# A change to a kernel

A Trainium2 kernel in raw Bass. Each change is traced through the code before it is run; then its result is given, and at the end why.

## The inputs

The reference program's inputs, by name, type and shape:

~~~text
x: float32 [4096, 64]
adj: int32 [4096, 4096]
L0_gnn_W: float32 [64, 64]
L0_gnn_a: float32 [128, 1]
L1_gnn_weight_w: float32 [64, 64]
L1_gnn_weight_a: float32 [128, 1]
L1_gnn_bias: float32 [64]
L2_gnn_W: float32 [64, 64]
L2_gnn_a: float32 [128, 1]
L3_gnn_W: float32 [64, 64]
L3_gnn_a: float32 [128, 1]
~~~

## The kernel

This version passes the check below. Parts that the changes do not touch are left out, as marked.

~~~python
from contextlib import ExitStack
import numpy as np
import concourse.bass as bass
from concourse import mybir
ALU = mybir.AluOpType
ACT = mybir.ActivationFunctionType
AX = mybir.AxisListType.X
F32 = mybir.dt.float32
F16 = mybir.dt.float16
BF16 = mybir.dt.bfloat16
I32 = mybir.dt.int32
P = 128
N = 4096
F = 64
TILES = N // P
LAYERS = 4
# ... lines 17 to 22 left out
BITS = 16
WORDS = N // BITS
WORDS_C = P // BITS
TCOL = F
SCOL = F + 1
WX = F + 2
UNIT = 64
UNITS = [24, 11, 9, 8, 7, 7, 6, 6] + [5] * 4 + [4] * 12 + [3] * 8
ROOM = [96] + [16] * 19 + [8] * 12
_UBASE = [sum(UNITS[:k]) for k in range(TILES + 1)]
OFFSET = [_UBASE[k] * UNIT % P for k in range(TILES)]
FIRST = [_UBASE[k] * UNIT // P for k in range(TILES + 1)]
CHUNKS = [-(-(OFFSET[k] + UNITS[k] * UNIT) // P) for k in range(TILES)]
PLACE = [sum(CHUNKS[:k]) for k in range(TILES + 1)]
NCH = FIRST[TILES]
assert _UBASE[TILES] * UNIT % P == 0
MAXC = max(CHUNKS)
MAXR = max(ROOM)
# ... lines 41 to 46 stand in the diff
TURN_OF = [TILE_AT.index(k) for k in range(TILES)]
CHUNK_AT = [c for k0, n in BATCHES for c in range(FIRST[k0], FIRST[k0 + n])]
CHUNK0 = [sum(FIRST[k0 + n] - FIRST[k0] for k0, n in BATCHES[:b]) for b in range(len(BATCHES) + 1)]
BATCH_OF_CHUNK = {c: b for b, (k0, n) in enumerate(BATCHES) for c in range(FIRST[k0], FIRST[k0 + n])}
BMAX = 4
PART = 16
PART_ROOM = 24
# ... lines 54 to 60 stand in the diff
GATHER_START = 2
GATHER_SHARE = 3
GROUP = 4
GROUPS = TILES // GROUP
PAIRS = GROUP // 2
SEG = 4
SEGS = []
for _k in range(TILES):
    for _c in range(0, CHUNKS[_k], SEG):
        SEGS.append((_k, _c, min(SEG, CHUNKS[_k] - _c)))
# ... lines 71 to 80 left out
def tile_of(stage, i):
    k = i - LAG[stage]
    return k if 0 <= k < TILES else None
def segs(k):
    return () if k is None else range(SEG0[k], SEG0[k] + SEGN[k])
# ... lines 86 to 92 stand in the diff
    total = FIRST[k0 + n] - FIRST[k0]
    return [(c, min(per, total - c)) for c in range(0, total, per)]
PIECE0 = [sum(len(pieces(j)) for j in range(b)) for b in range(len(BATCHES) + 1)]
def gat_kernel(nc, x_in, adj, adj_t, weights, bias, consts, out):
    with ExitStack() as ctx:
        def sb(name, shape, dt):
            return ctx.enter_context(nc.sbuf_tensor(name, shape, dt))
        def bank(name):
            return ctx.enter_context(nc.psum_tensor(name, [P, 512], F32))
        def sem(name):
            return ctx.enter_context(nc.semaphore(name))
        table = [nc.dram_tensor(f"table{l}", [N, WX], F32, kind="Internal").ap() for l in range(LAYERS)]
# ... lines 105 to 111 stand in the diff
        ones_b = sb("ones_b", [P, P], BF16)
        found = sb("found", [P, 2, LANES * PART_ROOM], F32)
        fix_f = sb("fix_f", [3, TILES * (WORDS_C + 1)], F32)
        fix = sb("fix", [3, TILES * (WORDS_C + 1)], BF16)
        ident_b = sb("ident_b", [P, P], BF16)
        slot_row = sb("slot_row", [P, MAXC * P], F16)
        bit_mask = sb("bit_mask", [P, BITS], I32)
        wx = sb("wx", [2 * F, LAYERS, WX], F32)
        wt = sb("wt", [F, 2, F], F32)
        wx_pair = sb("wx_pair", [2 * F, LAYERS, 2, WX], F32)
        bias_sb = sb("bias_sb", [P, F], F32)
        x = sb("x", [P, TILES, F], F32)
        wh = sb("wh", [P, TILES, WX], F32)
# ... lines 125 to 127 left out
        sum_wh = sb("sum_wh", [P, F], F32)
        arena = sb("arena", [P, 4, N], I32)
        masks = arena[:, 3, :].bitcast(BF16).rearrange("p (b n) -> p b n", b=2)
        key = sb("key", [P, 2, BMAX, WORDS], F32)
# ... lines 132 to 157 stand in the diff
        score = arena[:, 0:2, :].bitcast(F32).rearrange("p a n -> p (a n)")[:, 0:RING * SEG * P].rearrange(
            "p (r n) -> p r n", r=RING)
        slots_t = arena[:, 2, :].bitcast(F32).rearrange("p (r n) -> p r n", r=TRING)
        dense_t = sb("dense_t", [P, SEG * P], F32)
# ... lines 162 to 179 left out
        off_ps = banks[2]
        list_ps = [banks[3], banks[4]]
# ... lines 182 to 195 left out
        codes_read = sem("codes_read")
        nbr_made = sem("nbr_made")
        cast_made = sem("cast_made")
        deg_made = sem("deg_made")
        off_made = sem("off_made")
        slots_made = sem("slots_made")
        list_made = sem("list_made")
        list_read = sem("list_read")
        word_made = sem("word_made")
        word_turned = sem("word_turned")
        col_made = sem("col_made")
        col_used = sem("col_used")
        starts_made = sem("starts_made")
        ends_made = sem("ends_made")
        penalty_made = sem("penalty_made")
        index_made = sem("index_made")
        over_made = sem("over_made")
        over_summed = sem("over_summed")
        flag_made = sem("flag_made")
        x_made = sem("x_made")
        xt_made = sem("xt_made")
        xt_copied = sem("xt_copied")
# ... lines 218 to 223 stand in the diff
        sum_copied = sem("sum_copied")
        score_made = sem("score_made")
        slope_made = sem("slope_made")
        sloped = sem("sloped")
# ... lines 228 to 252 left out
        d_var = sem("d_var")
        d_ln = sem("d_ln")
        d_rstd = sem("d_rstd")
        d_x = sem("d_x")
# ... lines 257 to 263 stand in the diff
        def _(sp):
            sp.dma_start(wx[0:F, :, :], weights).then_inc(loaded, 16)
            sp.dma_start(wx[F:2 * F, :, :], weights).then_inc(loaded, 16)
            sp.dma_start(packed[:, :], consts["packed"]).then_inc(loaded, 16)
            sp.dma_start(fix_f[:, :], consts["fix"]).then_inc(loaded, 16)
            sp.dma_start(bit_mask[:, :], consts["bit_mask"]).then_inc(loaded, 16)
            for t, k in enumerate(TILE_AT):
                if t >= 3:
                    sp.wait_ge(mask_made, t - 2)
                sp.dma_start(arena[:, t % 3, :], adj_t[k]).then_inc(adj_loaded[t % 3], 16)
                if t == 0:
                    sp.dma_start(x[:, :, :], x_in).then_inc(x_loaded, 16)
                    sp.dma_start(slot_row[:, :], consts["slot_row"]).then_inc(slots_loaded, 16)
                    sp.dma_start(bias_sb[:, :], bias.rearrange("(o f) -> o f", o=1).broadcast_to([P, F])).then_inc(
                        slots_loaded, 16)
            sp.wait_ge(flag_made, 1)
            over_flag = sp.value_load(flag[0:1, 0:1], min_val=0, max_val=1)
            with sp.If(over_flag == 0):
                for l in range(LAYERS):
                    for g in range(GROUPS):
# ... lines 284 to 297 stand in the diff
                        sp.wait_ge(d_x, l * TILES + k + 1)
                        sp.dma_start(arena[:, 0, :], adj[bass.ts(k, P), :]).then_inc(d_adj, 16)
                sp.wait_ge(d_x, LAYERS * TILES + 1)
                sp.dma_start(out, x[:, :, :]).then_inc(stored, 16)
                sp.wait_ge(stored, 16)
                sp.wait_ge(written, 16)
        @block.gpsimd
        def _(pool):
            def columns(b):
                k0, n = BATCHES[b]
# ... lines 308 to 323 stand in the diff
                for at in range(started[0], min(started[0] + count, CHUNK0[made])):
                    c = CHUNK_AT[at]
                    b = BATCH_OF_CHUNK[c]
                    if at == CHUNK0[b]:
                        pool.wait_ge(index_made, b + 1)
                    gather(0, TILES_OF_CHUNK[c][0], c)
# ... lines 330 to 332 left out
            for b in range(len(BATCHES)):
                if b == GATHER_START:
                    pool.wait_ge(written, 16)
# ... lines 336 to 340 left out
                        gather_some(GATHER_SHARE, b - 1)
            gather_some(NCH, len(BATCHES) - 1)
            gather_some(NCH, len(BATCHES))
            pool.wait_ge(flag_made, 1)
# ... lines 345 to 354 stand in the diff
        @block.tensor
        def _(pe):
            def turn_rows(n, g, bank_free, free):
                if free >= 1:
                    pe.wait_ge(bank_free, free)
                for j in range(PAIRS):
                    k, at = g * GROUP + 2 * j, (n % 2 * PAIRS + j) * P
                    t = nc.tensor.transpose(xt_ps[:, at:at + P],
                                            x[:, k:k + 2, :].rearrange("p k f -> p (k f)"), ident[:, :])
                t.then_inc(xt_made, 1)
            def project_rows(n, l, dst=wh_ps):
# ... lines 366 to 368 left out
                for j in range(PAIRS):
                    t = nc.tensor.matmul(dst[:, 2 * j * WX:2 * (j + 1) * WX], xt[:, n % 2, j * P:(j + 1) * P],
# ... lines 371 to 378 left out
            for l in range(LAYERS):
# ... lines 380 to 385 left out
            pe.wait_ge(wx_copied, LAYERS)
            pe.wait_ge(cast_made, 1)
            def pack(t):
                pe.wait_ge(mask_made, t + 1)
                if t >= CODE_BANKS:
                    pe.wait_ge(codes_read, t - CODE_BANKS + 1)
                codes = codes_ps[t % CODE_BANKS]
                w = WORDS_C + 1
                nc.tensor.matmul(codes[:, 0:TILES * w], ones_b[0:3, :], fix[:, :], start=True, stop=False)
                for c in range(TILES):
                    ins = nc.tensor.matmul(codes[:, c * w:(c + 1) * w], masks[:, t % 2, c * P:(c + 1) * P],
# ... lines 397 to 405 stand in the diff
                pe.wait_ge(slots_made, b + 1)
                pe.wait_ge(nbr_made, b + 1)
                for j, (c0, nb) in enumerate(pieces(b)):
                    q = PIECE0[b] + j
                    if q >= 2:
                        pe.wait_ge(list_read, q - 1)
                    for c in range(c0, c0 + nb):
                        tiles = TILES_OF_CHUNK[FIRST[k0] + c]
                        for k in tiles:
                            at = (PLACE[k] - PLACE[k0] + FIRST[k0] + c - FIRST[k]) * P
# ... lines 416 to 422 stand in the diff
                    for t in range(TURN0[b], TURN0[b + 1]):
                        pack(t)
                        if 1 <= t <= GROUPS // 2:
                            project_rows(2 * t - 2, 0)
# ... lines 427 to 436 left out
            nc.tensor.matmul(off_ps[:, 0:1], ones[:, :], over_sum[:, :], start=True, stop=True).then_inc(over_summed, 1)
# ... lines 438 to 440 left out
            with pe.If(over_flag == 0):
                def spread(l, q):
                    k, c0, m = SEGS[q]
                    n = l * NSEG + q
                    pe.wait_ge(gathered[k], 16 * OWN[k] * (l + 1))
# ... lines 446 to 448 left out
                    c1 = FIRST[k] + c0
                    at = (PLACE[k] + c0) * P
                    nc.tensor.matmul(bank[:, 0:m * P], ident_b[:, :], penalty[:, at:at + m * P],
                                     start=True, stop=False)
                    for c in range(m):
                        t = nc.tensor.matmul(bank[:, c * P:(c + 1) * P],
                                             tcol_wide(xg[:, c1 + c, TCOL:TCOL + 1]), ident[:, :],
                                             start=False, stop=(c == m - 1))
                    t.then_inc(score_made, 1)
                def turn(l, q):
                    k, c0, m = SEGS[q]
# ... lines 460 to 467 left out
                def aggregate(l, q):
                    k, c0, m = SEGS[q]
# ... lines 470 to 529 left out
        def _(sc):
            def copy_wh(n, g, src=wh_ps):
                sc.wait_ge(wh_made, n + 1)
                nc.scalar.copy(wh[:, g * GROUP:(g + 1) * GROUP, :],
                               src[:, 0:GROUP * WX].rearrange("p (j f) -> p j f", j=GROUP)).then_inc(wh_copied, 1)
            def copy_xt(n, made):
                sc.wait_ge(xt_made, made)
                if n >= 2:
                    sc.wait_ge(wh_made, n - 1)
                nc.scalar.activation(xt[:, n % 2, :], xt_ps[:, n % 2 * PAIRS * P:(n % 2 + 1) * PAIRS * P], ACT.Copy,
                                     accum_out=xsum[:, n % GROUPS:n % GROUPS + 1]).then_inc(xt_copied, 1)
            def estimate_rstd(h, n, scale, asked, logged, answered, count):
                sc.wait_ge(asked, count)
                nc.scalar.activation(rstd[:, h, 0:n], var[:, h, 0:n], ACT.Ln, scale=scale).then_inc(logged, 1)
                sc.wait_ge(logged, count)
                nc.scalar.activation(rstd[:, h, 0:n], rstd[:, h, 0:n], ACT.Exp, scale=-0.5).then_inc(answered, 1)
            nc.scalar.preload_act_table_set("natural_log_exp_and_others")
            for l in range(LAYERS):
                sc.wait_ge(wt_done, l + 1)
                if l >= 1:
                    sc.wait_ge(wa_done, l)
                nc.scalar.copy(wt[:, :, :], xt_ps[0:F, 0:F].unsqueeze(1).broadcast_to([F, 2, F])).then_inc(wt_copied, 1)
            def make_mask(t):
                sc.wait_ge(adj_loaded[t % 3], 16 * (t // 3 + 1))
                if t >= 2:
                    sc.wait_ge(codes_made, t - 1)
                nc.scalar.activation(masks[:, t % 2, :], arena[:, t % 3, :], ACT.Sign, bias=half[:, :]).then_inc(mask_made, 1)
            for t in range(TILES):
                make_mask(t)
                if 2 <= t <= GROUPS // 2 + 1:
                    copy_wh(2 * t - 4, 2 * t - 4)
                    copy_wh(2 * t - 3, 2 * t - 3)
                if 1 <= t <= GROUPS // 2:
                    copy_xt(2 * t - 2, 2 * t)
# ... lines 564 to 570 stand in the diff
                def slope(l, q):
                    k, c0, m = SEGS[q]
                    n = l * NSEG + q
                    sc.wait_ge(score_made, n + 1)
                    if n >= RING:
                        sc.wait_ge(turned, n - RING + 1)
                    if k % GROUP == 0 and c0 == 0:
                        sc.wait_ge(slope_made, l * GROUPS + k // GROUP + 1)
                    nc.scalar.activation(score[:, n % RING, 0:m * P], score_ps[n % len(score_ps)][:, 0:m * P], ACT.Relu,
                                         bias=sloped_own[:, k:k + 1], scale=ALPHA[l] - 1.0).then_inc(sloped, 1)
                def exponentials(l, q):
                    k, c0, m = SEGS[q]
                    n = l * NSEG + q
                    sc.wait_ge(max_made, l * TILES + k + 1)
# ... lines 585 to 587 left out
                def copy_turned(l, q):
                    k, c0, m = SEGS[q]
                    n = l * NSEG + q
                    sc.wait_ge(turned, n + 1)
                    if n >= TRING:
                        sc.wait_ge(aggregated, n - TRING + 1)
                    nc.scalar.copy(slots_t[:, n % TRING, 0:m * P], turned_ps[n % 2][:, 0:m * P]).then_inc(turned_copied, 1)
                def elu_part(l, g):
                    sc.wait_ge(agg_read, l * GROUPS + g + 1)
                    nc.scalar.activation(elow[:, g % 2, :, :], num[:, g % 2, :, :], ACT.Exp).then_inc(elow_made, 1)
                for l in range(LAYERS):
                    for i in range(ROUNDS):
# ... lines 600 to 602 left out
                        if g is not None and l < LAYERS - 1:
                            copy_wh((l + 1) * GROUPS + g, g)
                        g = group_of("copy_x", i)
                        if g is not None and l < LAYERS - 1:
# ... lines 607 to 617 left out
            with sc.Else():
                e = 0
                for l in range(LAYERS):
# ... lines 621 to 623 left out
                    for k in range(TILES):
                        n = l * TILES + k
                        sc.wait_ge(d_trow, n + 1)
# ... lines 627 to 629 left out
                    sc.wait_ge(d_trow_copied, (l + 1) * TILES)
                    sc.wait_ge(d_slope, l + 1)
                    with sc.Fori(0, TILES) as k:
                        sc.wait_ge(d_x, l * TILES + k + 1)
                        nc.scalar.activation(z, arena[:, 3, :].bitcast(F32), ACT.Identity,
                                             bias=sloped_own[:, bass.ds(k, 1)], scale=ALPHA[l]).then_inc(d_z, 1)
                        sc.wait_ge(d_max, l * TILES + k + 1)
                        nc.scalar.activation(z, arena[:, 1, :].bitcast(F32), ACT.Exp, bias=neg_max[:, 0:1],
                                             accum_out=seg_sum[:, 0:1]).then_inc(d_exp, 1)
                        for c4 in range(TILES // 4):
                            sc.wait_ge(d_turned, (l * TILES + k) * (TILES // 4) + c4 + 1)
                            nc.scalar.copy(dense_t[:, :], turned_ps[0][:, :]).then_inc(d_turned_copied, 1)
                        sc.wait_ge(d_low, l * TILES + k + 1)
# ... lines 643 to 645 left out
        def _(v):
            steps = [0]
            def link(ins):
                steps[0] += 1
                ins.then_inc(dve, 1)
                v.wait_ge(dve, steps[0])
# ... lines 652 to 657 left out
            for dst, src in [(packer, packer_f), (fix, fix_f), (ones_b, ones), (before, before_f), (ident_b, ident)]:
                t = nc.vector.tensor_copy(dst[:, :], src[:, :])
# ... lines 660 to 664 left out
            for l in range(LAYERS):
# ... lines 666 to 671 left out
            lane = [(dve, 0)] * max(BMAX, LANES)
            counts = {}
            def ready(j=None):
                for at in set(lane if j is None else [lane[j]]):
                    if at[1] > 0:
                        v.wait_ge(*at)
            def done(ins, j=None, signal=None):
                signal = signal or dve
                if signal is dve:
                    steps[0] += 1
                    count = steps[0]
                else:
                    count = counts[signal] = counts.get(signal, 0) + 1
                ins.then_inc(signal, 1)
                for t in range(len(lane)) if j is None else [j]:
                    lane[t] = (signal, count)
            def sum_columns(l):
                v.wait_ge(xt_copied, (l + 1) * GROUPS)
                nc.vector.tensor_reduce(x_total[:, :], xsum[:, :], AX, ALU.add).then_inc(total_made, 1)
            def first_round(k, j, room):
                v.wait_ge(codes_made, TURN_OF[k] + 1)
                both = codes_ps[TURN_OF[k] % CODE_BANKS][:, 0:TILES * (WORDS_C + 1)].rearrange("p (c w) -> p c w", w=WORDS_C + 1)
                parts = SPLIT if room > PART else 1
                each = room // parts
# ... lines 696 to 703 stand in the diff
                        done(nc.vector.match_replace(
                            out=key[:, 0, j + t, 0:WORDS // parts].rearrange("p (c w) -> p c w", w=WORDS_C),
                            in_to_replace=top[:, j * room + t * each:j * room + t * each + 8],
                            in_values=both[:, t::parts, 0:WORDS_C], imm_value=0.0), j + t,
                            codes_read if t == parts - 1 else None)
            def top_rounds(n, room, dst, buf, width, first=0):
                cur = 0
                for r in range(first, room // 8):
                    for j in range(n):
                        at = j * room + 8 * r
                        ready(j)
                        done(nc.vector.max(out=dst[:, at:at + 8], in_=buf(cur, j)), j)
                    if r < room // 8 - 1:
                        for j in range(n):
                            at = j * room + 8 * r
                            ready(j)
                            done(nc.vector.match_replace(out=buf(1 - cur, j), in_to_replace=dst[:, at:at + 8],
                                                         in_values=buf(cur, j), imm_value=0.0), j)
                        cur = 1 - cur
            def slot_rows(b):
                k0, n = BATCHES[b]
                total = (PLACE[k0 + n] - PLACE[k0]) * P
# ... lines 726 to 754 stand in the diff
                                             bit_mask[:, :].unsqueeze(1).broadcast_to(wide), ALU.bitwise_and))
                if b >= 1:
# ... lines 757 to 768 stand in the diff
                done(nc.vector.scalar_tensor_tensor(out=cand[:, 0, 0:places * BITS], in0=bitv[:, 0:places * BITS],
                                                    scalar=0.0, in1=colv[:, 0:places * BITS], op0=ALU.is_gt,
                                                    op1=ALU.mult), None, col_used)
                if room > PART:
                    w = PART * BITS
                    parts = room // PART
                    top_rounds(parts, PART_ROOM, found[:, 0, :], lambda cur, j: cand[:, cur, j * w:(j + 1) * w], w)
                    ready()
                    top_rounds(1, room, nbr, lambda cur, j: found[:, cur, 0:parts * PART_ROOM], parts * PART_ROOM)
                    ready()
                    done(nc.vector.tensor_scalar(found[:, 0, 0:room], nbr[:, 0:room], 0.0, None, ALU.is_gt))
                    ready()
                    done(nc.vector.tensor_reduce(limits[:, 0, k0:k0 + 1], found[:, 0, 0:room], AX, ALU.add))
                else:
                    w = room * BITS
                    top_rounds(n, room, nbr, lambda cur, j: cand[:, cur, j * w:(j + 1) * w], w)
                ready()
                done(nc.vector.tensor_scalar(lists_h[:, :, 0:room], nbr[:, 0:places].rearrange("p (t r) -> p t r", r=room),
                                             float(-1 - CENTER), None, ALU.add), None, nbr_made)
            def pick_neighbours(b):
                k0, n = BATCHES[b]
                room = ROOM[k0]
                v.wait_ge(slots_made, b + 1)
                nc.vector.tensor_scalar(penalty[:, PLACE[k0] * P:PLACE[k0 + n] * P],
                                        inrow[:, 0:(PLACE[k0 + n] - PLACE[k0]) * P], 1.0, -MASKED,
                                        ALU.subtract, ALU.mult).then_inc(penalty_made, 1)
                for i, (c0, nb) in enumerate(pieces(b)):
                    q = PIECE0[b] + i
                    h = q % 2
                    c1 = FIRST[k0] + c0
                    v.wait_ge(list_made, q + 1)
                    lists = list_ps[h][:, 0:nb * (room + 1)].rearrange("p (c r) -> p c r", r=room + 1)
                    shape = [P, nb, room]
                    pk = pick[:, h, 0:nb * room].rearrange("p (c r) -> p c r", r=room)
                    rk = rank[:, h, 0:nb]
                    link(nc.vector.tensor_tensor(rk, slot_col[:, c1:c1 + nb], lists[:, :, room], ALU.subtract))
                    link(nc.vector.tensor_tensor(pk, room_row[:, 0:room].unsqueeze(1).broadcast_to(shape),
                                                 rk.unsqueeze(2).broadcast_to(shape), ALU.is_equal))
                    nc.vector.tensor_tensor(pk, pk, lists[:, :, 0:room], ALU.mult).then_inc(list_read, 1)
                    v.wait_ge(list_read, q + 1)
                    link(nc.vector.tensor_reduce(picked[:, h, 0:nb], pk, AX, ALU.add))
                    link(nc.vector.tensor_scalar(picked[:, h, 0:nb], picked[:, h, 0:nb], -float(CENTER), CENTER - 1.0,
                                                 ALU.max, ALU.min))
                    t = nc.vector.tensor_scalar(index[:, c1:c1 + nb], picked[:, h, 0:nb], float(CENTER), None, ALU.add)
                t.then_inc(index_made, 1)
            for b, (k0, n) in enumerate(BATCHES):
                for k in range(k0, k0 + n):
                    first_round(k, k - k0, ROOM[k0])
                list_neighbours(b)
            pick_neighbours(len(BATCHES) - 1)
            sum_columns(0)
            ready()
# ... lines 821 to 826 stand in the diff
            nc.vector.tensor_scalar(flag[0:1, 0:1], off_ps[0:1, 0:1], 0.0, None, ALU.is_gt).then_inc(flag_made, 1)
            v.wait_ge(flag_made, 1)
            over_flag = v.value_load(flag[0:1, 0:1], min_val=0, max_val=1)
            def center(link, h, n, asked):
                wide = [P, n, F]
                y, st, sq = res[:, h, 0:n, :], stat[:, h, 0:n], num[:, h, 0:n, :]
                link(nc.vector.tensor_reduce(st, y, AX, ALU.add))
                link(nc.vector.tensor_scalar(st, st, -1.0 / F, None, ALU.mult))
                link(nc.vector.tensor_tensor(y, y, st.unsqueeze(2).broadcast_to(wide), ALU.add))
                link(nc.vector.tensor_tensor(sq, y, y, ALU.mult))
                link(nc.vector.tensor_reduce(st, sq, AX, ALU.add))
                nc.vector.tensor_scalar(var[:, h, 0:n], st, 1.0 / F, EPS, ALU.mult, ALU.add).then_inc(asked, 1)
            def scale_rows(link, h, n, xs, answered, count, last):
                y, st, r, va = res[:, h, 0:n, :], stat[:, h, 0:n], rstd[:, h, 0:n], var[:, h, 0:n]
                v.wait_ge(answered, count)
                link(nc.vector.tensor_tensor(st, r, r, ALU.mult))
                link(nc.vector.tensor_tensor(st, st, va, ALU.mult))
                link(nc.vector.tensor_scalar(st, st, -0.5, 1.5, ALU.mult, ALU.add))
                link(nc.vector.tensor_tensor(st, st, r, ALU.mult))
                last(nc.vector.tensor_tensor(xs, y, st.unsqueeze(2).broadcast_to([P, n, F]), ALU.mult))
            with v.If(over_flag == 0):
                def slope(l, g):
                    k = g * GROUP
                    nc.vector.tensor_scalar(sloped_own[:, k:k + GROUP], wh[:, k:k + GROUP, SCOL], ALPHA[l] - 1.0, None,
                                            ALU.mult).then_inc(slope_made, 1)
                def mask_scores(l, k):
                    for q in segs(k):
                        _, c0, m = SEGS[q]
# ... lines 855 to 857 left out
                        nc.vector.tensor_tensor_reduce(out=y, in0=score_ps[n % len(score_ps)][:, 0:m * P], in1=y, scale=1.0,
                                                       scalar=MASKED, op0=ALU.add, op1=ALU.max,
# ... lines 860 to 866 left out
                    nc.vector.tensor_scalar(neg_max[:, k:k + 1], rm, FLOOR, -1.0, ALU.max, ALU.mult).then_inc(max_made, 1)
                def combine(l, g):
                    k0, h = g * GROUP, g % 2
# ... lines 870 to 889 left out
                    if ELU[l]:
                        nc.vector.scalar_tensor_tensor(out=res[:, h, :, :], in0=y, scalar=0.0, in1=xs,
                                                       op0=ALU.max, op1=ALU.add).then_inc(res_made, 1)
                    else:
                        nc.vector.tensor_tensor(res[:, h, :, :], y, xs, ALU.add).then_inc(res_made, 1)
                def norm_stats(l, g):
# ... lines 896 to 908 left out
                    nc.vector.tensor_scalar(var[:, h, :], mean_var[:, h, :, 1], -0.5, -0.5 * EPS, ALU.mult,
                                            ALU.add).then_inc(var_made, 1)
                    nc.vector.tensor_tensor(y, y, mean_var[:, h, :, 0].unsqueeze(2).broadcast_to([P, GROUP, F]),
                                            ALU.subtract).then_inc(centered, 1)
                def norm_rows(l, g):
# ... lines 914 to 920 left out
                    nc.vector.tensor_tensor(x[:, g * GROUP:(g + 1) * GROUP, :], res[:, h, :, :],
                                            st.unsqueeze(2).broadcast_to([P, GROUP, F]), ALU.mult).then_inc(x_made, 1)
                for l in range(LAYERS):
                    for i in range(ROUNDS):
# ... lines 925 to 928 left out
                        if i == 0:
# ... lines 930 to 932 left out
                            nc.vector.tensor_scalar(sum_wh[:, :], wh_ps[:, 0:F], 1.0 / N, None,
                                                    ALU.mult).then_inc(sum_copied, 1)
# ... lines 935 to 954 left out
            with v.Else():
                nc.vector.memset(stat[:, 0, 0:1], 0.0).then_inc(d_x, 1)
                v.wait_ge(d_x, 1)
                for l in range(LAYERS):
# ... lines 959 to 962 left out
                    nc.vector.tensor_scalar(sloped_own[:, :], wh[:, :, SCOL], ALPHA[l], None, ALU.mult).then_inc(d_slope, 1)
# ... lines 964 to 967 left out
                    with v.Fori(0, TILES) as k:
# ... lines 969 to 974 left out
                        dlink(nc.vector.tensor_scalar(pen, adj_sb, 0, MASKED, ALU.is_le, ALU.mult))
                        v.wait_ge(d_z, l * TILES + k + 1)
                        dlink(nc.vector.scalar_tensor_tensor(out=z, in0=trow, scalar=own[:, bass.ds(k, 1)], in1=z,
                                                             op0=ALU.add, op1=ALU.max))
                        dlink(nc.vector.tensor_tensor(pen, pen, z, ALU.add))
                        dlink(nc.vector.tensor_reduce(row_max[:, 0:1], pen, AX, ALU.max))
                        nc.vector.tensor_scalar(neg_max[:, 0:1], row_max[:, 0:1], -1.0, None, ALU.mult).then_inc(d_max, 1)
                        v.wait_ge(d_agg, l * TILES + k + 1)
                        dlink(nc.vector.reciprocal(den[:, 0:1], seg_sum[:, 0:1]))
                        dlink(nc.vector.tensor_scalar(num[:, 0, 0, :], agg_ps[0][:, 0:F], den[:, 0:1], None, ALU.mult))
                        xs = x[:, bass.ds(k, 1), :]
                        if l == BIAS_LAYER:
                            dlink(nc.vector.tensor_tensor(num[:, 0, 0, :], num[:, 0, 0, :], bias_sb[:, :], ALU.add))
                        nc.vector.tensor_scalar(low[:, 0, 0, :], num[:, 0, 0, :], 0.0, None, ALU.min).then_inc(d_low, 1)
                        if ELU[l]:
                            dlink(nc.vector.scalar_tensor_tensor(out=res[:, 0, 0:1, :], in0=num[:, 0, 0:1, :], scalar=0.0, in1=xs,
                                                                 op0=ALU.max, op1=ALU.add))
                            v.wait_ge(d_elow, l * TILES + k + 1)
                            dlink(nc.vector.scalar_tensor_tensor(out=res[:, 0, 0:1, :], in0=elow[:, 0, 0:1, :], scalar=-1.0,
                                                                 in1=res[:, 0, 0:1, :], op0=ALU.add, op1=ALU.add))
                        else:
                            dlink(nc.vector.tensor_tensor(res[:, 0, 0:1, :], num[:, 0, 0:1, :], xs, ALU.add))
                            v.wait_ge(d_elow, l * TILES + k + 1)
                        def last(ins):
                            ins.then_inc(d_x, 1)
                            v.wait_ge(d_x, l * TILES + k + 2)
                        center(dlink, 0, 1, d_var)
                        scale_rows(dlink, 0, 1, xs, d_rstd, l * TILES + k + 1, last)
                        while n[0] < per:
                            dlink(nc.vector.tensor_copy(stat[:, 0, 0:1], den[:, 0:1]))
# ... lines 1005 to 1023 stand in the diff
        "slot_row": rows(np.arange(MAXC * P)).astype(np.float16),
        "bit_mask": rows(WORDS << np.arange(BITS)).astype(np.int32),
    }
def kernel(x, adj, L0_gnn_W, L0_gnn_a, L1_gnn_weight_w, L1_gnn_weight_a, L1_gnn_bias,
# ... lines 1028 to 1033 left out
    adj_t = adj.reshape(TILES, P, TILES, P).transpose(0, 3, 2, 1).reshape(TILES, P, N)
    layers = [(L0_gnn_W, L0_gnn_a), (L1_gnn_weight_w, L1_gnn_weight_a), (L2_gnn_W, L2_gnn_a), (L3_gnn_W, L3_gnn_a)]
    weights = _np.stack([_np.concatenate([_np.asarray(w), _np.asarray(a).reshape(2, F).T], axis=1) for w, a in layers],
                        axis=1)
    feeds = {"x": _np.asarray(x).reshape(TILES, P, F).transpose(1, 0, 2), "adj": adj, "adj_t": adj_t,
# ... lines 1039 to 1050 left out
    return _np.asarray(out_x).reshape(P, TILES, F).transpose(1, 0, 2).reshape(N, F)
~~~

## The check

Each version is built for the chip and then run in the instruction-level simulator with its race detector on. The run must end, and the outputs must be finite and agree with the reference within bounds. A version can fail by a data race, a semaphore race, a deadlock, NaN or inf, wrong values, a read of memory that it has not written, or a refusal by the build. The simulator fills memory that was never written with NaN and refuses most reads of bytes that still belong to an earlier tile.

## Change 1, to the kernel above

~~~diff
--- before.py
+++ after.py
@@ -41,6 +41,13 @@
 TILES_OF_CHUNK = [[k for k in range(TILES) if FIRST[k] <= c < FIRST[k] + CHUNKS[k]] for c in range(NCH)]
 OWN = [sum(1 for t in TILES_OF_CHUNK if t[0] == k) for k in range(TILES)]
 CENTER = N // 2
+LOW_GROUPS = 5
+LOW = LOW_GROUPS * 4
+PARTED = 8
+SURE = [7, 2, 1, 1, 1, 0, 1, 1]
+SURE_CHUNKS = [[FIRST[k] + (OFFSET[k] > 0) + i for i in range(SURE[k])] for k in range(PARTED)]
+SURE_SLOTS = [(SURE[k] + (OFFSET[k] > 0)) * P - OFFSET[k] if SURE[k] else 0 for k in range(PARTED)]
+EARLY = [c for chunks in SURE_CHUNKS for c in chunks]
 BATCHES = [(0, 1), (20, 4), (24, 4), (1, 3), (4, 4), (8, 4), (12, 4), (16, 4), (28, 2), (30, 2)]
 TURN0 = [sum(n for _, n in BATCHES[:b]) for b in range(len(BATCHES) + 1)]
 TILE_AT = [k for k0, n in BATCHES for k in range(k0, k0 + n)]
@@ -54,7 +61,7 @@
 LANES = max(ROOM) // PART
 SPLIT = 2
 for _k, _n in BATCHES:
-    assert len(set(ROOM[_k:_k + _n])) == 1 and OFFSET[_k] == 0
+    assert len(set(ROOM[_k:_k + _n])) == 1 and OFFSET[_k] == 0 and (_k >= PARTED or _k + _n <= PARTED)
 MAXB = max(n * ROOM[k] for k, n in BATCHES)
 MAXBC = max(sum(CHUNKS[k:k + n]) for k, n in BATCHES)
 CODE_BANKS = 3
@@ -86,7 +93,7 @@
 def group_of(stage, i):
     k = i - LAG[stage]
     return k // GROUP if 0 <= k < TILES and k % GROUP == GROUP - 1 else None
-CONST_WIDTHS = [P, P, P, WORDS_C + 1, NCH, MAXR, BITS, TILES, 2 * TILES]
+CONST_WIDTHS = [P, P, P, WORDS_C + 1, NCH, MAXR, BITS, TILES, 3 * TILES]
 def pieces(b):
     k0, n = BATCHES[b]
     per = 512 // (ROOM[k0] + 1)
@@ -105,7 +112,7 @@
         packed = sb("packed", [P, sum(CONST_WIDTHS)], F32)
         ident, ones, before_f, packer_f, slot_col, room_row, bit_next, half_less, limits_row = [
             packed[:, sum(CONST_WIDTHS[:i]):sum(CONST_WIDTHS[:i + 1])] for i in range(len(CONST_WIDTHS))]
-        limits = limits_row.rearrange("p (a k) -> p a k", a=2)
+        limits = limits_row.rearrange("p (a k) -> p a k", a=3)
         before = sb("before", [P, P], BF16)
         packer = sb("packer", [P, WORDS_C + 1], BF16)
         half = sb("half", [P, 1], F32)
@@ -132,26 +139,32 @@
         top = sb("top", [P, MAXB], F32)
         topi = sb("topi", [P, MAXB], I32)
         word = sb("word", [P, MAXB], I32)
+        lane_of = sb("lane_of", [P, MAXB], I32)
         word_f = sb("word_f", [P, MAXB], F32)
         bitv = sb("bitv", [P, MAXB * BITS], I32)
         colv = sb("colv", [P, MAXB * BITS], F32)
         cand = sb("cand", [P, 2, MAXB * BITS], F32)
         nbr = sb("nbr", [P, MAXB], F32)
-        nbrh = sb("nbrh", [P, 2, MAXB + BMAX], F16)
+        nbrh = sb("nbrh", [P, 2, MAXB + 2 * BMAX], F16)
         deg = sb("deg", [P, TILES], F32)
-        degb = sb("degb", [P, BMAX], BF16)
+        deg_part = sb("deg_part", [P, 2, BMAX], F32)
+        degb = sb("degb", [P, 2 * BMAX], BF16)
+        low_start = sb("low_start", [P, BMAX], F32)
+        low_end = sb("low_end", [P, BMAX], F32)
+        low_less = sb("low_less", [P, BMAX], F32)
         from_start = sb("from_start", [P, TILES], F32)
         from_end = sb("from_end", [P, TILES], F32)
         begun = sb("begun", [P, MAXBC * P], BF16)
         ended = sb("ended", [P, MAXBC * P], BF16)
         inrow = sb("inrow", [P, MAXBC * P], BF16)
+        inlow = sb("inlow", [P, MAXBC * P], BF16)
         penalty = sb("penalty", [P, PLACE[TILES] * P], BF16)
         rank = sb("rank", [P, 2, MAXBC], F32)
         pick = sb("pick", [P, 2, 512], F32)
         picked = sb("picked", [P, 2, MAXBC], F32)
         index = sb("index", [P, NCH], I32)
         lonely = sb("lonely", [P, TILES], F32)
-        over = sb("over", [P, 2, TILES], F32)
+        over = sb("over", [P, 3, TILES], F32)
         over_sum = sb("over_sum", [P, 1], F32)
         flag = sb("flag", [1, 1], I32)
         xg = sb("xg", [P, NCH, WX], F32)
@@ -218,6 +231,7 @@
         wh_made = sem("wh_made")
         wh_copied = sem("wh_copied")
         written = sem("written")
+        low_written = sem("low_written")
         gathered = [sem(f"gathered{k}") for k in range(TILES)]
         total_made = sem("total_made")
         sum_made = sem("sum_made")
@@ -257,7 +271,7 @@
         d_dve = sem("d_dve")
         NLOAD = 5
         block = ctx.enter_context(nc.Block())
-        tab_v = [t.rearrange("(p k) f -> p k f", p=P) for t in table]
+        tab_v = [t.rearrange("(g p j) f -> p g j f", g=GROUPS, p=P) for t in table]
         def tcol_wide(ap):
             return ap.broadcast_to([P, P])
         @block.sync
@@ -284,14 +298,15 @@
                         if l < LAYERS - 1:
                             n = (l + 1) * GROUPS + g
                             sp.wait_ge(wh_copied, n + 1)
-                            sp.dma_start(tab_v[l + 1][:, g * GROUP:(g + 1) * GROUP, :],
-                                         wh[:, g * GROUP:(g + 1) * GROUP, :]).then_inc(written, 16)
+                            sp.dma_start(tab_v[l + 1][:, g, :, :], wh[:, g * GROUP:(g + 1) * GROUP, :]).then_inc(
+                                low_written if g < LOW_GROUPS else written, 16)
                         else:
                             sp.wait_ge(x_made, l * GROUPS + g + 1)
                             sp.dma_start(out[:, g * GROUP:(g + 1) * GROUP, :],
                                          x[:, g * GROUP:(g + 1) * GROUP, :]).then_inc(stored, 16)
                 sp.wait_ge(stored, 16 * GROUPS)
-                sp.wait_ge(written, 16 * (1 + (LAYERS - 1) * GROUPS))
+                sp.wait_ge(low_written, 16 * (LAYERS - 1) * LOW_GROUPS)
+                sp.wait_ge(written, 16 * (1 + (LAYERS - 1) * (GROUPS - LOW_GROUPS)))
             with sp.Else():
                 for l in range(LAYERS):
                     with sp.Fori(0, TILES) as k:
@@ -308,16 +323,17 @@
                 places = n * ROOM[k0]
                 wide = [P, places, BITS]
                 pool.wait_ge(word_made, b + 1)
-                nc.gpsimd.tensor_copy(word_f[:, 0:places], word[:, 0:places]).then_inc(word_turned, 1)
+                nc.gpsimd.tensor_tensor(word_f[:, 0:places], word[:, 0:places], lane_of[:, 0:places],
+                                        ALU.add).then_inc(word_turned, 1)
                 pool.wait_ge(word_turned, b + 1)
                 if b >= 1:
                     pool.wait_ge(col_used, b)
                 nc.gpsimd.tensor_tensor(colv[:, 0:places * BITS].rearrange("p (r b) -> p r b", b=BITS),
                                         word_f[:, 0:places].unsqueeze(2).broadcast_to(wide),
                                         bit_next[:, :].unsqueeze(1).broadcast_to(wide), ALU.add).then_inc(col_made, 1)
-            def gather(l, k, c):
+            def gather(l, k, c, rows=N):
                 pool.indirect_dma_start(
-                    out=xg[:, c, :], out_offset=None, in_=table[l][:, :],
+                    out=xg[:, c, :], out_offset=None, in_=table[l][0:rows, :],
                     in_offset=bass.IndirectOffsetOnAxis(ap=index[:, c:c + 1], axis=0),
                 ).then_inc(gathered[k], 16)
             def gather_some(count, made):
@@ -345,10 +361,13 @@
             over_flag = pool.value_load(flag[0:1, 0:1], min_val=0, max_val=1)
             with pool.If(over_flag == 0):
                 for l in range(1, LAYERS):
-                    pool.wait_ge(written, 16 * (1 + l * GROUPS))
-                    for k in range(TILES):
-                        for c in range(FIRST[k] + CHUNKS[k] - OWN[k], FIRST[k] + CHUNKS[k]):
-                            gather(l, k, c)
+                    pool.wait_ge(low_written, 16 * l * LOW_GROUPS)
+                    for c in EARLY:
+                        gather(l, TILES_OF_CHUNK[c][0], c, LOW * P)
+                    pool.wait_ge(written, 16 * (1 + l * (GROUPS - LOW_GROUPS)))
+                    for c in range(NCH):
+                        if c not in EARLY:
+                            gather(l, TILES_OF_CHUNK[c][0], c)
             with pool.Else():
                 for k in range(TILES):
                     pool.wait_ge(gathered[k], 16 * OWN[k])
@@ -397,9 +416,13 @@
                                            packer[:, :], start=False, stop=(c == TILES - 1))
                 ins.then_inc(codes_made, 1)
             def first_slots(b):
+                k0, n = BATCHES[b]
                 pe.wait_ge(deg_made, b + 1)
-                nc.tensor.matmul(off_ps[:, 0:BATCHES[b][1]], before[:, :], degb[:, 0:BATCHES[b][1]],
-                                 start=True, stop=True).then_inc(off_made, 1)
+                t = nc.tensor.matmul(off_ps[:, 0:n], before[:, :], degb[:, 0:n], start=True, stop=True)
+                if k0 < PARTED:
+                    nc.tensor.matmul(off_ps[:, n:2 * n], before[:, :], degb[:, n:2 * n], start=True, stop=False)
+                    t = nc.tensor.matmul(off_ps[:, n:2 * n], ones_b[:, :], degb[:, 0:n], start=False, stop=True)
+                t.then_inc(off_made, 1)
             def lists(b):
                 k0, n = BATCHES[b]
                 w = ROOM[k0] + 1
@@ -416,7 +439,11 @@
                             t = nc.tensor.matmul(list_ps[q % 2][:, (c - c0) * w:(c - c0 + 1) * w],
                                                  inrow[:, at:at + P],
                                                  nbrh[:, b % 2, (k - k0) * w:(k - k0 + 1) * w],
-                                                 start=(k == tiles[0]), stop=(k == tiles[-1]))
+                                                 start=(k == tiles[0]), stop=(k == tiles[-1] and k0 >= PARTED))
+                            if k0 < PARTED:
+                                t = nc.tensor.matmul(list_ps[q % 2][:, (c - c0 + 1) * w - 1:(c - c0 + 1) * w],
+                                                     inlow[:, at:at + P], nbrh[:, b % 2, n * w + k - k0:n * w + k - k0 + 1],
+                                                     start=False, stop=(k == tiles[-1]))
                     t.then_inc(list_made, 1)
             for b in range(len(BATCHES) + 1):
                 if b < len(BATCHES):
@@ -564,7 +591,7 @@
                     copy_xt(2 * t - 1, 2 * t)
                 if t == GROUPS // 2 + 1:
                     sc.wait_ge(wh_copied, GROUPS)
-                    sc.dma_start(tab_v[0], wh[:, :, :]).then_inc(written, 16)
+                    sc.dma_start(tab_v[0], wh[:, :, :].rearrange("p (g j) f -> p g j f", g=GROUPS)).then_inc(written, 16)
             sc.wait_ge(flag_made, 1)
             over_flag = sc.value_load(flag[0:1, 0:1], min_val=0, max_val=1)
             with sc.If(over_flag == 0):
@@ -696,8 +723,12 @@
                 for t in range(parts):
                     words = both[:, t::parts, 0:WORDS_C]
                     done(nc.vector.max(out=top[:, j * room + t * each:j * room + t * each + 8], in_=words), j + t)
-                done(nc.vector.tensor_reduce(deg[:, k:k + 1], both[:, :, WORDS_C], AX, ALU.add), j,
-                     codes_read if room == 8 else None)
+                if k < PARTED:
+                    nc.vector.tensor_reduce(deg_part[:, 0, j:j + 1], both[:, 0:LOW, WORDS_C], AX, ALU.add)
+                    done(nc.vector.tensor_reduce(deg_part[:, 1, j:j + 1], both[:, LOW:TILES, WORDS_C], AX, ALU.add), j)
+                else:
+                    done(nc.vector.tensor_reduce(deg[:, k:k + 1], both[:, :, WORDS_C], AX, ALU.add), j,
+                         codes_read if room == 8 else None)
                 if room > 8:
                     for t in range(parts):
                         ready(j + t)
@@ -726,29 +757,41 @@
                 v.wait_ge(ends_made, b + 1)
                 if b == 0:
                     v.wait_ge(slots_loaded, 32)
-                for k in range(k0, k0 + n):
-                    at, w = (PLACE[k] - PLACE[k0]) * P, CHUNKS[k] * P
-                    nc.vector.tensor_scalar(begun[:, at:at + w], slot_row[:, 0:w], from_start[:, k:k + 1], 0.0,
-                                            ALU.add, ALU.is_gt)
-                    t = nc.vector.tensor_scalar(ended[:, at:at + w], slot_row[:, 0:w], from_end[:, k:k + 1], 0.0,
+                def between(dst, first, last):
+                    for j in range(n):
+                        at, w = (PLACE[k0 + j] - PLACE[k0]) * P, CHUNKS[k0 + j] * P
+                        nc.vector.tensor_scalar(begun[:, at:at + w], slot_row[:, 0:w], first[:, j:j + 1], 0.0,
                                                 ALU.add, ALU.is_gt)
-                link(t)
-                nc.vector.tensor_tensor(inrow[:, 0:total], begun[:, 0:total], ended[:, 0:total],
-                                        ALU.subtract).then_inc(slots_made, 1)
+                        t = nc.vector.tensor_scalar(ended[:, at:at + w], slot_row[:, 0:w], last[:, j:j + 1], 0.0,
+                                                    ALU.add, ALU.is_gt)
+                    link(t)
+                    return nc.vector.tensor_tensor(dst[:, 0:total], begun[:, 0:total], ended[:, 0:total], ALU.subtract)
+                t = between(inrow, from_start[:, k0:k0 + n], from_end[:, k0:k0 + n])
+                if k0 < PARTED:
+                    link(t)
+                    link(between(inlow, low_start, low_end))
+                    t = nc.vector.tensor_tensor(inrow[:, 0:total], inrow[:, 0:total], inlow[:, 0:total], ALU.add)
+                t.then_inc(slots_made, 1)
             def list_neighbours(b):
                 k0, n = BATCHES[b]
                 room = ROOM[k0]
                 places = n * room
                 ready()
-                done(nc.vector.tensor_copy(degb[:, 0:n], deg[:, k0:k0 + n]), None, deg_made)
+                if k0 < PARTED:
+                    done(nc.vector.tensor_tensor(deg[:, k0:k0 + n], deg_part[:, 0, 0:n], deg_part[:, 1, 0:n], ALU.add))
+                    done(nc.vector.tensor_copy(degb[:, 0:2 * n].rearrange("p (a j) -> p a j", a=2),
+                                               deg_part[:, :, 0:n]), None, deg_made)
+                else:
+                    done(nc.vector.tensor_copy(degb[:, 0:n], deg[:, k0:k0 + n]), None, deg_made)
                 parts = SPLIT if room > PART else 1
                 top_rounds(n * parts, room // parts, top, lambda cur, j: key[:, cur, j, 0:WORDS // parts],
                            WORDS // parts, first=1)
                 ready()
                 done(nc.vector.tensor_copy(topi[:, 0:places], top[:, 0:places]))
                 ready()
-                done(nc.vector.tensor_scalar(word[:, 0:places], topi[:, 0:places], WORDS - 1, None,
-                                             ALU.bitwise_and), None, word_made)
+                nc.vector.tensor_scalar(lane_of[:, 0:places], topi[:, 0:places], GROUP - 1, None, ALU.bitwise_and)
+                done(nc.vector.tensor_scalar(word[:, 0:places], topi[:, 0:places], WORDS - GROUP, 4,
+                                             ALU.bitwise_and, ALU.logical_shift_left), None, word_made)
                 wide = [P, places, BITS]
                 done(nc.vector.tensor_tensor(bitv[:, 0:places * BITS].rearrange("p (r b) -> p r b", b=BITS),
                                              topi[:, 0:places].unsqueeze(2).broadcast_to(wide),
@@ -757,12 +800,29 @@
                     pick_neighbours(b - 1)
                 v.wait_ge(off_made, b + 1)
                 start, end = from_start[:, k0:k0 + n], from_end[:, k0:k0 + n]
-                nc.vector.scalar_tensor_tensor(out=start, in0=off_ps[:, 0:n], scalar=-1.0, in1=half_less[:, k0:k0 + n],
-                                               op0=ALU.mult, op1=ALU.add).then_inc(starts_made, 1)
-                v.wait_ge(starts_made, b + 1)
-                nc.vector.tensor_tensor(end, start, deg[:, k0:k0 + n], ALU.subtract).then_inc(ends_made, 1)
                 lists_h = nbrh[:, b % 2, 0:n * (room + 1)].rearrange("p (t r) -> p t r", r=room + 1)
-                nc.vector.tensor_scalar(lists_h[:, :, room], off_ps[:, 0:n], 16.0 * CENTER, None, ALU.min)
+                if k0 < PARTED:
+                    low_s, low_e, less = low_start[:, 0:n], low_end[:, 0:n], low_less[:, 0:n]
+                    nc.vector.tensor_scalar(lists_h[:, :, room], off_ps[:, n:2 * n], 16.0 * CENTER, None, ALU.min)
+                    nc.vector.tensor_tensor(less, off_ps[:, 0:n], deg_part[:, 1, 0:n], ALU.subtract)
+                    nc.vector.scalar_tensor_tensor(out=low_s, in0=off_ps[:, 0:n], scalar=-1.0, in1=half_less[:, k0:k0 + n],
+                                                   op0=ALU.mult, op1=ALU.add)
+                    nc.vector.scalar_tensor_tensor(out=start, in0=off_ps[:, n:2 * n], scalar=-1.0,
+                                                   in1=half_less[:, k0:k0 + n], op0=ALU.mult,
+                                                   op1=ALU.add).then_inc(starts_made, 1)
+                    v.wait_ge(starts_made, b + 1)
+                    nc.vector.tensor_tensor(low_e, low_s, deg_part[:, 0, 0:n], ALU.subtract)
+                    link(nc.vector.tensor_tensor(less, less, off_ps[:, n:2 * n], ALU.subtract))
+                    nc.vector.tensor_scalar(nbrh[:, b % 2, n * (room + 1):n * (room + 2)], less, 16.0 * CENTER,
+                                            -16.0 * CENTER, ALU.min, ALU.max)
+                    nc.vector.tensor_tensor(end, start, deg_part[:, 1, 0:n], ALU.subtract).then_inc(ends_made, 1)
+                else:
+                    nc.vector.scalar_tensor_tensor(out=start, in0=off_ps[:, 0:n], scalar=-1.0,
+                                                   in1=half_less[:, k0:k0 + n], op0=ALU.mult,
+                                                   op1=ALU.add).then_inc(starts_made, 1)
+                    v.wait_ge(starts_made, b + 1)
+                    nc.vector.tensor_scalar(lists_h[:, :, room], off_ps[:, 0:n], 16.0 * CENTER, None, ALU.min)
+                    nc.vector.tensor_tensor(end, start, deg[:, k0:k0 + n], ALU.subtract).then_inc(ends_made, 1)
                 slot_rows(b)
                 ready()
                 v.wait_ge(col_made, b + 1)
@@ -821,6 +881,7 @@
             link(nc.vector.tensor_scalar(lonely[:, :], deg[:, :], 0.0, None, ALU.is_equal))
             link(nc.vector.tensor_tensor(over[:, 0, :], deg[:, :], limits[:, 0, :], ALU.is_gt))
             link(nc.vector.tensor_tensor(over[:, 1, :], from_end[:, :], limits[:, 1, :], ALU.is_lt))
+            link(nc.vector.tensor_tensor(over[:, 2, :], from_start[:, :], limits[:, 2, :], ALU.is_gt))
             nc.vector.tensor_reduce(over_sum[:, :], over[:, :, :].rearrange("p a b -> p (a b)"), AX,
                                     ALU.add).then_inc(over_made, 1)
             v.wait_ge(over_summed, 1)
@@ -1005,19 +1066,20 @@
 def _constants():
     p = np.arange(P)
     packer = np.zeros((P, WORDS_C + 1), np.float32)
-    packer[p, p % WORDS_C] = WORDS * 2.0 ** (p // WORDS_C) / 2
+    packer[p, p // BITS] = WORDS * 2.0 ** (p % BITS) / 2
     packer[:, WORDS_C] = 0.5
     fix = np.zeros((3, TILES, WORDS_C + 1), np.float32)
     fix[0, :, 0:WORDS_C] = WORDS * 2.0 ** BITS / 2
     fix[1, :, 0:WORDS_C] = -WORDS / 2
-    fix[2, :, 0:WORDS_C] = np.arange(WORDS).reshape(WORDS_C, TILES).T
+    fix[2, :, 0:WORDS_C] = np.arange(WORDS).reshape(GROUPS, WORDS_C, GROUP).transpose(0, 2, 1).reshape(TILES, WORDS_C)
     fix[0, :, WORDS_C] = P / 2
     slot = np.concatenate([np.arange(u * UNIT) for u in UNITS]).reshape(NCH, P).T
     def rows(a):
         return np.broadcast_to(np.asarray(a), (P, len(a)))
     packed = [np.eye(P), np.ones((P, P)), p[:, None] < p[None, :], packer, slot,
-              rows(np.arange(MAXR)), rows(WORDS * np.arange(BITS) + 1), rows([0.5 - o for o in OFFSET]),
-              rows(ROOM + [-(OFFSET[k] + UNITS[k] * UNIT) for k in range(TILES)])]
+              rows(np.arange(MAXR)), rows(GROUP * np.arange(BITS) + 1), rows([0.5 - o for o in OFFSET]),
+              rows(ROOM + [-(OFFSET[k] + UNITS[k] * UNIT) for k in range(TILES)] +
+                   [0.75 - OFFSET[k] - SURE_SLOTS[k] if k < PARTED and SURE[k] else 1e9 for k in range(TILES)])]
     return {
         "packed": np.concatenate([a.astype(np.float32) for a in packed], axis=1),
         "fix": fix.reshape(3, -1),
~~~

### Trace

1. Hunks in order.
 - Constants: LOW = 20, PARTED = 8, SURE lists, EARLY; an assert on batches; CONST_WIDTHS last entry 3*TILES; `limits` a=3.
 - SBUF: `lane_of`, `deg_part`, `low_start`, `low_end`, `low_less`, `inlow` new; `nbrh`, `degb`, `over` wider. Semaphore `low_written` new.
 - `tab_v` is now "(g p j)"; SP table writes split over `low_written`/`written`.
 - Pool: `word_f` = word + lane_of; gathers split into EARLY (rows 0:2560) and the rest.
 - PE: `first_slots` writes off_ps columns 0:2n; `lists` adds a one-column matmul from `inlow`.
 - ScalarE: layer 0 table write in the new layout.
 - VectorE: split degrees, new word decode, `between`, low/high starts, `over[:, 2]`.
 - Host: packer, fix, bit_next, limits.

2. Row numbering. Node (tile c=4g+j, partition p) is stored at row 512g+4p+j. With p=16w+bit, `packer[p, p // BITS]` puts it in word w at that bit. `fix[2]` gives tile c, word w the id 32g+4w+j. Decode: `WORDS - GROUP` = 252, shifted by 4, gives 512g+64w; `lane_of` = id & 3 = j; `bit_next` = 4*bit+1. The sum is 512g+64w+4bit+j+1, row plus one. Last case: g=7, w=7, j=3, bit=15 gives 3584+448+60+3+1 = 4096. The following `-1 - CENTER` gives 2047, exact in F16. Ids to 255 are exact in BF16. The encoding agrees.

3. Is `lane_of` ordered with Pool? VectorE writes it just before the word instruction carrying `word_made`, and Pool waits `word_made, b + 1`. VectorE's next rewrite follows its `v.wait_ge(col_made, b + 1)`, and col_made follows `word_turned`. Both directions close. The Pool operands are all SBUF; int32 inputs to an fp32 output below 4096 are exact in the fp32 path. Each Pool core reads its own partitions, and `word_turned` is waited before colv.

4. Degrees. For k<8, `deg_part[:, 0, j]` sums tiles 0..19 and the other half 20..31. Does the missing `codes_read` matter? It was on the reduce only when room == 8; rooms here are 96 and 16, so match_replace carries it. The first reduce has no increment, but VectorE is a strict FIFO, and the next one is covered by `done` before `ready()`. `degb` holds n low then n high values; its earlier PE reader is behind `off_made`, waited in the previous batch.

5. `first_slots`, batch 0, n=1: column 0 = prefix of low degrees; column 1 = prefix of high (start=True) plus ones_b times low (start=False). The start clears bits of the bank, not data, and column 0 is finished. Column 1's bit is set, so the second product adds. `off_made` sits on the last matmul. For n=4 the columns are 0:4 and 4:8, within degb's 8. VectorE takes one PSUM input per instruction: `less` uses off_ps[:, 0:n] with deg_part, then less with off_ps[:, n:2n]. The next PE write needs the next `deg_made`, later in the VectorE queue than all these reads.

6. Do ranks agree with list order? `top_rounds` emits descending rows, so high neighbours come first. A high slot needs rank slot-off_high; a low slot needs dhigh+slot-off_low. The main column carries off_high, and `less` = off_low-dhigh-off_high is added where `inlow` is one, so low slots see off_low-dhigh. Correct. With tile 0 holding at most 24*64=1536 slots, these integers stay inside F16's exact range of 2048; an overfull tile is caught by `over[:, 1]`.

7. Starts and ends. low_s and less are written before the instruction carrying `starts_made`, which is waited before low_e reads low_s. The second less subtraction is linked before the clamp. end carries `ends_made`, waited in slot_rows. `between(inrow)` is linked before begun/ended are rewritten; `between(inlow)` is linked before the union. slots_made falls on the union. Is inlow rewritten while PE reads it? `pick_neighbours(b - 1)` waits every list_made of b-1 before slot_rows(b). Closed.

8. `lists`. nbrh extent: batch 0 uses n*(room+2)=98, batches 3 and 4 use at most 72; the row is 96+8=104. The extra matmul hits column w-1 of the same chunk, whose bit the main matmul has set. Chunk 28, shared by tiles 4 and 5, starts only at k=4 and then only adds. The next chunk's start clears bits after the previous chunk is complete. The stop on a sub-region has the form of `pack`; the flag has no effect by the Trainium skill (PSUM).

9. EARLY. UBASE = 0,24,35,44,52,59,66,72,78; OFFSET is 64 at k=2 and 5. FIRST = 0,12,17,22,26,29,33,36. EARLY = 0..6, 12, 13, 18, 22, 26, 33, 36. Chunk 18 covers slots 64..191 of tile 2; SURE_SLOTS = 192. `over[:, 2]` fires when 0.5-off_high > 0.75-SURE_SLOTS, that is off_high < SURE_SLOTS. Without the flag all early slots are low, with indices below 2560, inside `table[l][0:rows, :]`. Otherwise the dense branch runs.

10. Can an early gather overwrite xg still being read? Pool waits `low_written, 16 * l * LOW_GROUPS`. Group 4 of the new wh needs x of tiles 16..19 from the previous layer, after aggregation of tiles 0..7. The chunks in EARLY belong only to those tiles, chunk 18 only to tile 2. The stage bodies are partly left out, but wh of a group comes from its finished x. High groups write rows 2560 and up, disjoint from the early source. Other gathers also wait `written, 16 * (1 + 3l)`.

11. Semaphore counts. low_written: 80, 160, 240; SP's final wait is 16*3*5=240. written: 64, 112, 160; final 16*(1+9)=160. Could layer 2's increments meet layer 1's wait? They need layer 1's gathers, behind that wait. Each chunk is gathered once per layer, so gathered[k] still reaches 16*OWN[k]*(l+1). Tile 2's shared chunk 17 is counted on gathered[1], waited earlier on PE. No cycle: low writes need only the previous layer.

12. Contiguous 16-node words could be denser. In tile 0 a lane of 16 words may hold over 24 neighbours. `limits[:, 0, k0:k0 + 1]` is the count found, so deg exceeds it and the dense branch runs; it does not read the table. limits, over and constants are all 96 wide.

13. Space. inlow is 15*128*2 = 3840 B; lane_of 384, limits 128, over 128, the rest about 120: near 4.6 KB per partition. Several declarations are left out, so the total cannot be formed; the visible buffers are large, which leaves some risk of refusal.

14. Weighing: no certain fault appears. The riskiest access is the early gather into xg and from a half-written table, closed by `pool.wait_ge(low_written, 16 * l * LOW_GROUPS)` and the 0:2560 slice. The remaining doubt is SBUF room. The version is expected to pass.

Verdict before the run: it passes the check (chance of passing: 84 in 100).

### Result

The version was refused by the build.

~~~text
AssertionError: tensor_tensor on nc.gpsimd: add with in0 dt.int32, in1 dt.int32 and out dt.float32 has no Pool-engine datapath: with a floating-point out the Pool engine runs only pow, or add, subtract and mult on floating-point inputs (neuron-cc: NCC_IBIR766 "the Pool engine only supports pow/add/subtract/mult for float TensorTensor", or NCC_IXCG966 / NCC_IXCG083 when in0 is a 32- or 64-bit integer); use nc.vector.tensor_tensor
  line 1110, in kernel: gat_kernel(nc, aps["x"], aps["adj"], aps["adj_t"], aps["weights"], aps["bias"],
  line 319, in gat_kernel: @block.gpsimd
  line 354, in _: columns(b)
  line 326, in columns: nc.gpsimd.tensor_tensor(word_f[:, 0:places], word[:, 0:places], lane_of[:, 0:places],
~~~

## Trying a fix

The message refuses the add in `columns(b)`: `word` and `lane_of` are int32 and `word_f` is F32, a combination that has no Pool datapath. Before the change this place held a `tensor_copy` of `word`; the line that adds `lane_of` set the fault off. Step 3 judged the operand kinds and called this add exact. As the next Pool add stands, the sum must still reach `word_f` as F32, because that add reads it as in0, beside the F32 `bit_next`. An int32 output would only move the mixed kinds to that add. The bitwise results also have to stay int32 when VectorE makes them. A repair has to supply the converted sum from VectorE, after both integer writes have completed, and give `word_made` only after it. Pool then needs no conversion and no `word_turned` wait. The other printed Pool compute, into `colv`, has F32 operands throughout.

~~~diff
--- before.py
+++ after.py
@@ -324,7 +324,4 @@
                 wide = [P, places, BITS]
                 pool.wait_ge(word_made, b + 1)
-                nc.gpsimd.tensor_tensor(word_f[:, 0:places], word[:, 0:places], lane_of[:, 0:places],
-                                        ALU.add).then_inc(word_turned, 1)
-                pool.wait_ge(word_turned, b + 1)
                 if b >= 1:
                     pool.wait_ge(col_used, b)
@@ -792,5 +789,8 @@
                 nc.vector.tensor_scalar(lane_of[:, 0:places], topi[:, 0:places], GROUP - 1, None, ALU.bitwise_and)
                 done(nc.vector.tensor_scalar(word[:, 0:places], topi[:, 0:places], WORDS - GROUP, 4,
-                                             ALU.bitwise_and, ALU.logical_shift_left), None, word_made)
+                                             ALU.bitwise_and, ALU.logical_shift_left))
+                ready()
+                done(nc.vector.tensor_tensor(word_f[:, 0:places], word[:, 0:places], lane_of[:, 0:places],
+                                             ALU.add), None, word_made)
                 wide = [P, places, BITS]
                 done(nc.vector.tensor_tensor(bitv[:, 0:places * BITS].rearrange("p (r b) -> p r b", b=BITS),
~~~

VectorE converts both integer inputs, all below 4096, so the F32 sum is exact. `ready()` waits for the word instruction, and Pool reads `word_f` behind `word_made`. The next rewrite of `word_f` follows the wait on `col_made`. `word_made` still rises once per batch, and no buffer is added. The remaining risks are a left-out wait on `word_turned` and a fault later in the build or run that the refusal hid; both weigh less than the direct cure. Chance of passing: 79 in 100.

The patched version passed the check.

The run confirms that the build takes the add on VectorE and that ordering and values pass; the patched version was not run on a chip. The patch cures the fault for the check. It gives up Pool's share of this conversion, moving it to VectorE. "A repair has to supply the converted sum from VectorE" is too strong: an all-int32 Pool add followed by a waited Pool `tensor_copy` is another candidate, untested.

## Why change 1 failed

The GPSIMD page of the Trainium skill describes an exact integer add where both inputs and the output share one 32-bit integer dtype; this instruction mixes dtypes. The refusal of the mix comes from the build's own rule, raised when `columns(b)` is first traced. Before the change a `tensor_copy` did the conversion, so no `tensor_tensor` met the mix, and the add into `colv` already read only floating-point operands.

On a chip. The build refuses this version, so no program exists and nothing reaches a chip.

The trace in hindsight. The forecast before the first run was wrong. Step 3 visited the faulty instruction and printed its dtypes, then passed it with "int32 inputs to an fp32 output below 4096 are exact in the fp32 path". That answers whether the value is exact, and assumes without checking that Pool has a form for this mix. The declarations, set beside the all-integer form on the GPSIMD page, showed that this add, with its F32 output, is not of that form. The acceptance of the replaced `tensor_copy` said nothing about a `tensor_tensor` add.

Step 13 put the small growth at about 120 bytes; `nbrh`, `deg_part`, `degb` and the three `low_` tiles add 16 + 32 + 8 + 48 = 104. With 3840, 384, 128 and 128 that makes 4584 bytes. Step 14 left SBUF room as the main doubt, but the patched version keeps these buffers and builds. Step 8 named the wrong chunk: tile 4 covers chunks 26 to 29 and `FIRST[5]` is 29, so tiles 4 and 5 share chunk 29, not 28; its point about the start flag holds for chunk 29.

To carry over. When a change puts a `tensor_tensor` on Pool, for instance in place of a `tensor_copy` that converts int32 to fp32, check the input and output dtypes together against the forms that Pool has, separately from whether the values would be exact.
